# A change to a kernel

A Trainium2 kernel in Tile for eight cores. Each change is traced through the code before it is run; then its result is given, and at the end why.

## The inputs

From the reference program:

~~~python
kernel_name = 'mk_seq_preln_d1_jaxref_r8_70b0e6'
~~~

The reference program's inputs, by name, type and shape, before any split over the cores:

~~~text
L0_attn_x: bfloat16 [1, 1024, 256]
L0_attn_Wq: bfloat16 [256, 256]
L0_attn_bq: bfloat16 [256]
L0_attn_Wk: bfloat16 [256, 256]
L0_attn_bk: bfloat16 [256]
L0_attn_Wv: bfloat16 [256, 256]
L0_attn_bv: bfloat16 [256]
L0_attn_Wo: bfloat16 [256, 256]
L0_attn_bo: bfloat16 [256]
L0_ffn_gate_w: bfloat16 [256, 768]
L0_ffn_up_w: bfloat16 [256, 768]
L0_ffn_down_w: bfloat16 [768, 256]
L0_ffn_gate_scale: bfloat16 [768]
L0_ffn_up_scale: bfloat16 [768]
L0_ffn_down_scale: bfloat16 [256]
~~~

## The kernel

This version passes the check below.

~~~python
import numpy as np
import ml_dtypes
from contextlib import ExitStack
import concourse.bass as bass
from concourse import mybir
from concourse.libnrt import CoreAddress, get_dma_mask_from_physical, logical_to_physical_core_id
BF = mybir.dt.bfloat16
F32 = mybir.dt.float32
I16 = mybir.dt.int16
ALU = mybir.AluOpType
ACTF = mybir.ActivationFunctionType
NORM2_MAX = 240.0 ** 2
G8 = [list(range(8))]
ALL8 = ("core_a", "core_b", "hbm")
NH, E, FI = 16, 256, 768
def input_shard_spec():
    return {"L0_attn_x": (None, ALL8, None)}
def _const_tables():
    hm = np.zeros((128, 8, 128), np.float32)
    for p in range(128):
        hm[p, p // 16] = 1.0
    d = np.arange(128) % 16
    theta = np.power(10000.0, -(d // 2 * 2).astype(np.float64) / 16.0).astype(np.float32)
    sign = np.where(d % 2 == 0, -1.0, 1.0)
    slot = np.arange(128)
    per = []
    for r in range(8):
        mask = (slot[:, None] <= 8 * np.arange(16)[None, :] + r).astype(np.float64)
        ang = ((128 * r + slot)[None, :].astype(np.float32) * theta[:, None]).astype(np.float64)
        per.append(np.concatenate([np.cos(ang), np.sin(ang) * sign[:, None], mask], axis=1))
    b = lambda a: a.astype(ml_dtypes.bfloat16)
    cen = (np.eye(256) - 1.0 / 256).reshape(2, 128, 256).transpose(1, 0, 2).reshape(128, 512)
    shm = np.where(np.arange(1031)[None, :] - 7 <= 8 * slot[:, None], 0.0, -1e30)
    return b(shm), b(np.concatenate([hm.reshape(128, 1024), cen], axis=1)), b(np.concatenate(per, axis=0))
def kernel(tc, ins, outs):
    nc = tc.nc
    out = outs[0]
    shm_np, hm_np, tab_np = _const_tables()
    shm_d = nc.inline_tensor(shm_np, name="shifted_mask")
    hm_d = nc.inline_tensor(hm_np, name="head_tab")
    tab_d = nc.inline_tensor(tab_np, name="core_tab")
    V, S, P, G, SP = nc.vector, nc.scalar, nc.tensor, nc.gpsimd, nc.sync
    with ExitStack() as st:
        sb = st.enter_context(tc.sbuf_pool(name="sb", bufs=1))
        ps = st.enter_context(tc.psum_pool(name="ps", bufs=1))
        T = lambda shape, dt, name: sb.tile(shape, dt, name=name)
        B = lambda bank, shape, dt, name, off=0: ps.tile(shape, dt, name=name, offset=2048 * bank + off)
        st.enter_context(tc.manual_schedule())
        x_sb = T([128, E], BF, "x_sb"); xb = T([128, E], BF, "xb"); xs = T([128, 258], BF, "xs"); xq_sb = T([128, 258], BF, "xq_sb"); bob = T([128, E], BF, "bob")
        tab = T([128, 272], BF, "tab"); ident = T([128, 128], BF, "ident"); hmc = T([128, 1536], BF, "hmc")
        hmx = hmc[:, 0:1024].rearrange("p (h q) -> p h q", h=8)
        cen = hmc[:, 1024:1536].rearrange("p (t e) -> p t e", t=2)
        wk = T([128, 2, E], BF, "wk"); wq = T([128, 2, E], BF, "wq")
        wv = T([128, 2, E], BF, "wv"); wo = T([128, 2, E], BF, "wo")
        brow = T([128, 3, E], BF, "brow"); brs = T([128, 2, E], BF, "brs"); scl = T([128, 384], BF, "scl"); uscol = T([128, 1], BF, "uscol"); usb = T([128, 1], F32, "usb")
        fw = T([128, 768], BF, "fw")
        wt = lambda n: ins[n][:, :].rearrange("(t p) e -> p t e", p=128)
        row = lambda n: ins[n][:].rearrange("(o f) -> o f", o=1)
        V.memset(brow[:], 0.0)
        SP.dma_start(out=x_sb[:], in_=ins["L0_attn_x"][0])
        SP.dma_start(out=bob[:], in_=row("L0_attn_bo").broadcast_to([128, E]))
        S.dma_start(out=wq[:], in_=wt("L0_attn_Wq"))
        S.dma_start(out=wk[:], in_=wt("L0_attn_Wk"))
        for i, b in enumerate(("bq", "bk", "bv")):
            G.dma_start(out=brow[0:1, i, :], in_=row("L0_attn_" + b))
        pid = SP.partition_id()
        S.dma_start(out=wv[:], in_=wt("L0_attn_Wv"))
        SP.dma_start(out=tab[:], in_=tab_d[bass.ds(pid * 128, 128), :])
        SP.dma_start(out=hmc[:], in_=hm_d[:, :])
        SP.dma_start(out=wo[:], in_=wt("L0_attn_Wo"))
        ti = SP.snap(pid * 3 // 4)
        SP.dma_start(out=fw[:, 0:256].rearrange("p (k c) -> p k c", k=2), in_=wt("L0_ffn_gate_w").rearrange("p k (t c) -> t p k c", t=6)[bass.ds(ti, 1)].rearrange("o p k c -> (o p) k c"))
        SP.dma_start(out=fw[:, 256:512].rearrange("p (k c) -> p k c", k=2), in_=wt("L0_ffn_up_w").rearrange("p k (t c) -> t p k c", t=6)[bass.ds(ti, 1)].rearrange("o p k c -> (o p) k c"))
        SP.dma_start(out=fw[:, 512:768], in_=ins["L0_ffn_down_w"][bass.ds(ti * 128, 128), :])
        SP.dma_start(out=scl[:, 0:128], in_=row("L0_ffn_gate_scale")[:, bass.ds(ti * 128, 128)].broadcast_to([128, 128]))
        SP.dma_start(out=uscol[:], in_=ins["L0_ffn_up_scale"][bass.ds(ti * 128, 128)].rearrange("(f o) -> f o", o=1))
        SP.dma_start(out=scl[:, 128:384], in_=row("L0_ffn_down_scale").broadcast_to([128, E]))
        mask = tab[:, 256:272]
        negm = T([128, 1024], BF, "negm")
        dz = T([128, 512], BF, "dz"); V.memset(dz[:], 0.0)
        mhalf = T([128, 1], F32, "mhalf"); V.memset(mhalf[:], -0.5)
        dum = T([128, 1], F32, "dum")
        S.activation(dum[:], mhalf[:], ACTF.Exp)
        avg = T([128, 1], BF, "avg"); V.memset(avg[:], 1.0 / E)
        onef = T([128, 128], BF, "onef"); V.memset(onef[:], 1.0)
        ones = onef[0:1, :]
        G.affine_select(out=ident[:], in_=onef[:], compare_op=ALU.is_equal, fill=0.0, base=0, pattern=[[-1, 128]], channel_multiplier=1)
        vp = T([128, NH, 17], BF, "vp")
        V.memset(vp[:, :, 16:17], 1.0)
        Pt = [T([128, 8, 128], BF, "P%d" % R) for R in range(8)]
        V.memset(Pt[4][:, :, 0:64], 0.0)
        V.memset(brs[:], 0.0)
        for R in (1, 2, 3):
            V.memset(Pt[R][:, :, 0:16 * R], 0.0)
        dmy = B(7, [128, 512], F32, "dmy")
        def spin(n, w=512, d=None):
            for _ in range(n):
                P.matmul((d or dmy)[:, 0:w], lhsT=dz[:, 0:128], rhs=dz[:, 0:w], start=True, stop=True)
        def ln_stats(src, nm):
            stt = T([128, 6], F32, nm + "s"); mv = T([128, 2], F32, nm + "mv")
            ve = T([128, 1], F32, nm + "ve"); rs = T([128, 1], F32, nm + "rs")
            V.bn_stats(stt[:], src)
            V.bn_aggr(mv[:], stt[:])
            V.tensor_scalar(ve[:], mv[:, 1:2], 1e-5, None, ALU.add)
            G.tensor_tensor(rs[:], ve[:], mhalf[:], ALU.pow)
            return mv, rs
        def ln_apply(dst, src, st_):
            V.tensor_scalar(dst, src, st_[0][:, 0:1], st_[1][:], ALU.subtract, ALU.mult)
        swp = lambda ap: ap.rearrange("p (i s) -> p i s", s=2)[:, :, ::-1]
        def w_transpose(p, w, t):
            for k in range(2):
                P.transpose(p[:, k, :], w[:, t, k * 128:(k + 1) * 128], ident[:])
        def bias_mm(p, bi, half):
            for s in range(2):
                P.matmul(p[:, s, :], lhsT=(brs if s else brow)[:, bi, half * 128:half * 128 + 128], rhs=onef[:], start=(s == 0), stop=False, skip_group_check=True)
        def proj(p, wT, half):
            for s in range(2):
                for k in range(2):
                    P.matmul(p[:, s, :], lhsT=wT[half][s][:, k, :], rhs=xnT[:, k, :], start=False, stop=(k == 1), skip_group_check=True)
        kg = [T([128, 8, 128], BF, "kg%d" % i) for i in range(2)]
        qg = [T([128, 128], BF, "qg%d" % i) for i in range(2)]
        vg = T([128, 8, NH * 17], BF, "vg")
        gug = T([128, 8, 512], BF, "gug"); o1g = T([128, 8, 256], BF, "o1g"); dng = T([128, 8, E], BF, "dng")
        ng = T([128, 8, 32], BF, "ng")
        ccm = tc.collective(replica_groups=G8, shared_outs=[xq_sb[:], kg[0][0:64], kg[0][64:128], qg[0][:], qg[1][:], kg[1][:], vg[:], ng[:], gug[:], o1g[:], dng[:]], sems=8)
        cc = ccm.__enter__()
        sems = cc.sems
        arriving = {}
        def bcast(i, dst, src, **kw):
            inc, dsts = arriving.get(i, (0, []))
            arriving[i] = (inc + cc.remote_dma_broadcast_einops(dst, src, remote_sem=sems[i], **kw), dsts + [dst])
        def acquire(i):
            cc.wait_inc(sems[i], arriving[i][0], acquire=arriving[i][1])
        wTs = {n: [[T([128, 2, 128], BF, "%sT%d%d" % (n, t, s)) for s in range(2)] for t in range(2)] for n in ("wq", "wk")}
        def evac_half(n, t, p):
            S.copy(wTs[n][t][0][:], p[:])
            S.copy(wTs[n][t][1][:].rearrange("p k (i s) -> p k i s", s=2), p[:].rearrange("p k (i s) -> p k i s", s=2)[:, :, :, ::-1])
        spin(5)
        stk = ln_stats(x_sb[:], "lnk")
        xn = T([128, E], BF, "xn"); xnT = T([128, 2, 128], BF, "xnT")
        for R in (7, 6):
            G.memset(Pt[R][:, :, 0:16 * R], 0.0)
        ln_apply(xn[:], x_sb[:], stk)
        V.tensor_copy(brs[0:1].rearrange("p k (i s) -> p (k i) s", s=2), swp(brow[0:1, 0:2, :].rearrange("p k f -> p (k f)")))
        pwT = [B(i, [128, 2, 128], BF, "pw%d" % i) for i in range(4)]
        wl = (("wq", 0, wq), ("wk", 0, wk), ("wq", 1, wq), ("wk", 1, wk))
        def w_prep(i):
            n, t, w = wl[i]
            w_transpose(pwT[i], w, t)
            evac_half(n, t, pwT[i])
        w_prep(0)
        spin(1, 256)
        w_prep(1)
        w_prep(2)
        pq = [B(4, [128, 2, 128], F32, "pq0"), B(0, [128, 2, 128], F32, "pq1")]
        pk = [B(5, [128, 2, 128], F32, "pk0"), B(1, [128, 2, 128], F32, "pk1")]
        xp = B(6, [128, 2, 128], BF, "xp")
        for k in range(2):
            P.transpose(xp[:, k, :], xn[:, k * 128:(k + 1) * 128], ident[:])
        sxb = T([128, 1], F32, "sxb"); mxb = T([128, 1], F32, "mxb")
        V.scalar_tensor_tensor(xb[:], x_sb[:], 1.0, bob[:], ALU.mult, ALU.add, accum_out=sxb[:])
        V.tensor_copy(xnT[:], xp[:])
        V.tensor_scalar(mxb[:], sxb[:], 1.0 / E, None, ALU.mult)
        V.tensor_scalar(xs[:, 0:256], xb[:], mxb[:], None, ALU.subtract)
        V.tensor_copy(xs[:, 256:258], mxb[:].broadcast_to([128, 2]))
        bcast(0, xq_sb[:], xs[:], rearrange="R (c S) f -> S (R c) f", sizes={"c": 16, "S": 8})
        fe = T([128, 768], BF, "fe"); fq = T([128, 768], BF, "fq")
        w_prep(3)
        bias_mm(pq[0], 0, 0)
        kT = [T([128, 128], BF, "kT%d" % i) for i in range(2)]
        qs = [T([128, 8, 16], BF, "qs%d" % i) for i in range(2)]
        t_ = {}
        def rmul(p, nm):
            t_[nm] = T([128, 2, 128], BF, "r" + nm)
            V.tensor_tensor(t_[nm][:], p[:], tab[:, 0:256].rearrange("p (s q) -> p s q", s=2), ALU.mult)
        def radd(dst, nm):
            r = (lambda ap: ap.rearrange("p (c s) -> p c s", s=8)) if nm[0] == "q" else (lambda ap: ap)
            V.tensor_tensor(dst, r(t_[nm][:, 0, :]), r(t_[nm][:, 1, :]), ALU.add)
        A2A = dict(rearrange="R p (S c) -> S p (R c)", sizes={"S": 8, "c": 16})
        qbd = [[T([128, 4, 128], BF, "qbd%d%d" % (i, g)) for g in range(2)] for i in range(2)]
        def expand(half, hgs=(0, 1), parts=(slice(0, 128),)):
            for hg in hgs:
                for c in parts:
                    V.tensor_tensor(qbd[half][hg][:, :, c], qg[half][:, c].unsqueeze(1).broadcast_to([128, 4, c.stop - c.start]), hmx[:, 4 * hg:4 * hg + 4, c], ALU.mult)
        proj(pq[0], wTs["wq"], 0)
        rmul(pq[0], "q0")
        bias_mm(pk[0], 1, 0)
        proj(pk[0], wTs["wk"], 0)
        rmul(pk[0], "k0")
        radd(qs[0][:].rearrange("p s c -> p c s"), "q0")
        radd(kT[0][:], "k0")
        bcast(1, qg[0][:], qs[0][:].rearrange("p s c -> p (s c)"), **A2A)
        for i, rows in enumerate((slice(0, 64), slice(64, 128))):
            bcast(2 + i, kg[0][rows], kT[0][rows, :], repeat="R p f -> S p R f")
        wvT = T([128, 2, E], BF, "wvT"); woc = T([128, 2, 258], BF, "woc")
        pwv = B(6, [128, 2, 2, 128], BF, "pwv")
        for t in range(2):
            w_transpose(pwv[:, t], wv, t)
        S.copy(wvT[:].rearrange("p k (t f) -> p t k f", t=2), pwv[:])
        bias_mm(pq[1], 0, 1)
        bias_mm(pk[1], 1, 1)
        proj(pq[1], wTs["wq"], 1)
        rmul(pq[1], "q1")
        proj(pk[1], wTs["wk"], 1)
        rmul(pk[1], "k1")
        acquire(1)
        expand(0, (0,), (slice(64, 128), slice(0, 64)))
        expand(0, (1,))
        pwc = B(6, [128, 2, E], F32, "pwc")
        pv = B(7, [128, 258], F32, "pv")
        P.matmul(pv[:, 0:256], lhsT=onef[:], rhs=brow[:, 2, :], start=True, stop=False, skip_group_check=True)
        for k in range(2):
            P.matmul(pv[:, 0:256], lhsT=xnT[:, k, :], rhs=wvT[:, k, :], start=False, stop=(k == 1), skip_group_check=True)
        for k in range(2):
            for t in range(2):
                P.matmul(pv[:, 256 + k:257 + k], lhsT=wo[:, t, k * 128:(k + 1) * 128], rhs=avg[:], start=False, stop=True, skip_group_check=True)
        for k in range(2):
            for t in range(2):
                P.matmul(pwc[:, k, :], lhsT=wo[:, t, k * 128:(k + 1) * 128], rhs=cen[:, t, :], start=(t == 0), stop=(t == 1))
        S.copy(vp[:, :, 0:16], pv[:, 0:256].rearrange("p (h d) -> p h d", d=16))
        S.copy(woc[:, :, 0:256], pwc[:])
        V.tensor_copy(woc[:, :, 256], pv[:, 256:258])
        G.memset(Pt[5][:, :, 0:80], 0.0)
        bcast(0, vg[:], vp[:].rearrange("p h d -> p (h d)"), repeat="R p f -> S p R f")
        radd(qs[1][:].rearrange("p s c -> p c s"), "q1")
        radd(kT[1][:], "k1")
        bcast(0, qg[1][:], qs[1][:].rearrange("p s c -> p (s c)"), **A2A)
        bcast(7, kg[1][:], kT[1][:], repeat="R p f -> S p R f")
        nm = T([128, 160], BF, "nm"); okf = T([128, 128], BF, "okf")
        G.memset(nm[:, 32:160], 0.0)
        G.memset(okf[:], 0.0)
        nrm = T([128, 32], BF, "nrm"); sq = [T([128, 128], BF, "sq%d" % i) for i in range(4)]
        for i, v in enumerate((kT[0][:], kT[1][:], qs[0][:].rearrange("p s c -> p (s c)"), qs[1][:].rearrange("p s c -> p (s c)"))):
            G.tensor_tensor(sq[i][:], v, v, ALU.mult)
        V.tensor_scalar(fe[:].bitcast(I16), fw[:].bitcast(I16), 0x7F80, None, ALU.bitwise_and)
        V.tensor_scalar(fe[:], fe[:], 2.0 ** -6, 24.0, ALU.max, ALU.mult)
        G.tensor_copy(usb[:], uscol[:])
        po = [B(6, [128, 8, 17], F32, "po0"), None]
        f2 = lambda t: t[:, 0:256].rearrange("p (k c) -> p k c", k=2)
        round_ops = [
            lambda: V.tensor_tensor(fw[:], fw[:], fe[:], ALU.add),
            lambda: (G.tensor_tensor(fw[:, 0:256], fw[:, 0:256], fe[:, 0:256], ALU.subtract),
                     G.tensor_tensor(fq[:, 256:512], fw[:, 256:512], fe[:, 256:512], ALU.subtract),
                     G.tensor_tensor(fw[:, 512:768], fw[:, 512:768], fe[:, 512:768], ALU.subtract)),
            lambda: V.tensor_tensor(f2(fq), f2(fw), scl[:, 0:128].unsqueeze(1).broadcast_to([128, 2, 128]), ALU.mult),
            lambda: V.scalar_tensor_tensor(fq[:, 512:768], fw[:, 512:768], usb[:], scl[:, 128:384], ALU.mult, ALU.mult),
        ]
        chunks = [(0, c) for c in ((4,), (0,), (1, 7), (2, 6), (3, 5))] + [(1, c) for c in ((0,), (1, 7), (2, 6), (3, 5), (4,))]
        SLB = (4, 2, 0)
        wocT = T([128, 2, 128], BF, "wocT"); o1w = T([128, 256], BF, "o1w")
        def woc_transposed():
            pt = B(7, [128, 2, 128], F32, "pwocT")
            for k in range(2):
                for t in range(2):
                    P.matmul(pt[:, k, :], lhsT=cen[:, t, k * 128:(k + 1) * 128], rhs=wo[:, t, 128:256], start=(t == 0), stop=(t == 1))
            V.tensor_copy(wocT[:], pt[:])
        def o1_weights():
            pt = B(7, [128, 256], F32, "po1w")
            for u in range(2):
                for k in range(2):
                    P.matmul(pt[:, u * 128:u * 128 + 128], lhsT=wocT[:, k, :], rhs=fq[:, u * 256 + k * 128:u * 256 + (k + 1) * 128], start=(k == 0), stop=(k == 1))
            V.tensor_copy(o1w[:], pt[:])
        sviews = {}
        def smm(c):
            half, Rs = chunks[c]
            one = Rs == (4,)
            Sp = B(SLB[c % 3], [128, 2, 256 if one else 512], F32, "S%d" % c)
            off = 0
            views = []
            for R in Rs:
                w = 128 - 16 * R
                for hg in range(2):
                    P.matmul(Sp[:, hg, off:off + 4 * w].rearrange("p (h q) -> p h q", h=4), lhsT=kg[half][:, R, :],
                             rhs=qbd[half][hg][:, :, 16 * R:], start=c != 9 or hg == 0, stop=True, skip_group_check=c == 9)
                for hg in range(2 if c == 9 else 0):
                    P.matmul(Sp[:, hg, off:off + 4 * w].rearrange("p (h q) -> p h q", h=4)[:, :, 0:16], lhsT=ident[:], rhs=mneg[:], start=False, stop=True, skip_group_check=True)
                views.append((R, Sp[:, :, off:off + 4 * w].rearrange("p g (h q) -> p g h q", h=4)))
                off += 4 * w
            sviews[c] = views
        def smm_split(c, hg):
            R, rows = chunks[c][1][0], slice(0, 128 if hg else 64)
            w = 128 - 16 * R
            Sp = B(SLB[c] + hg, [128, 4, w], F32, "S%d%d" % (c, hg))
            P.matmul(Sp[:], lhsT=kg[0][rows, R, :], rhs=qbd[0][hg][rows, :, 16 * R:], start=True, stop=True)
            sviews[c, hg] = Sp
        def exps_split(c, hg):
            R = chunks[c][1][0]
            S.activation(Pt[R][:, 4 * hg:4 * hg + 4, 16 * R:], sviews[c, hg][:], ACTF.Exp, scale=0.25)
        def exps(c):
            for R, v in sviews[c]:
                S.activation(Pt[R][:, :, 16 * R:].rearrange("p (g h) q -> p g h q", g=2), v, ACTF.Exp, scale=0.25)
        def masks(c):
            for R in chunks[c][1]:
                dg = Pt[R][:, :, 16 * R:16 * R + 16]
                V.tensor_tensor(dg, dg, mask.unsqueeze(1).broadcast_to([128, 8, 16]), ALU.mult)
        def scores(c):
            smm(c); exps(c); masks(c)
        def pvs(c):
            half, Rs = chunks[c]
            for R in Rs:
                for h in range(8):
                    P.matmul(po[half][:, h, :], lhsT=Pt[R][:, h, :], rhs=vg[:, R, (half * 8 + h) * 17:(half * 8 + h + 1) * 17],
                             start=c % 5 == 0 and h == 0, stop=True, skip_group_check=True)
        oT = T([128, 2, 128], BF, "oT")
        def safe_attention():
            sm = T([128, 1024], F32, "sm"); pb = T([128, 1024], BF, "pb"); pbT = T([128, 8, 128], BF, "pbT")
            rm = T([128, 1], F32, "rm"); nb = T([128, 1], F32, "nb")
            for half in range(2):
                pof = pgb[3][:, 0:136].rearrange("p (h d) -> p h d", h=8)
                P.matmul(pgb[3][:, 0:136], lhsT=dz[:, 0:128], rhs=dz[:, 0:136], start=True, stop=True)
                for h in range(8):
                    for b in range(2):
                        P.matmul(pgb[1 + b][:], lhsT=qbd[half][h // 4][:, h % 4, :],
                                 rhs=kg[half][:, 4 * b:4 * b + 4, :].rearrange("p r k -> p (r k)"), start=True, stop=True)
                    for b in range(2):
                        V.tensor_tensor(sm[:, 512 * b:512 * b + 512], pgb[1 + b][:], negm[:, 512 * b:512 * b + 512], ALU.add)
                    V.tensor_reduce(rm[:], sm[:], mybir.AxisListType.X, ALU.max)
                    V.tensor_scalar(nb[:], rm[:], -0.25, None, ALU.mult)
                    S.activation(pb[:], sm[:], ACTF.Exp, bias=nb[:], scale=0.25)
                    ptf = pgb[0][:].bitcast(BF).rearrange("p (r k) -> p r k", r=8)
                    for R in range(8):
                        P.transpose(ptf[:, R, :], pb[:, 128 * R:128 * R + 128], ident[:])
                    V.tensor_copy(pbT[:], ptf)
                    for R in range(8):
                        P.matmul(pof[:, h, :], lhsT=pbT[:, R, :], rhs=vg[:, R, (half * 8 + h) * 17:(half * 8 + h + 1) * 17],
                                 start=False, stop=True, skip_group_check=True)
                rd = T([128, 8], F32, "rdf%d" % half); on = T([128, 8, 16], BF, "onf%d" % half)
                V.reciprocal(rd[:], pof[:, :, 16])
                V.tensor_tensor(on[:], pof[:, :, 0:16], rd[:].unsqueeze(2).broadcast_to([128, 8, 16]), ALU.mult)
                opf = pgb[0][:, 0:64].bitcast(BF)
                P.transpose(opf, on[:].rearrange("p h d -> p (h d)"), ident[:])
                V.tensor_copy(oT[:, half, :], opf)
            for i in (None, 0, 1):
                if i != 1:
                    x1c(i)
                x1cc(i)
            h_copy()
            for g in range(4):
                gu_base(g)
                gu_o1(g)
            stats()
        def normalise(half):
            rd = T([128, 8], F32, "rd%d" % half); on = T([128, 8, 16], BF, "on%d" % half)
            V.reciprocal(rd[:], po[half][:, :, 16])
            V.tensor_tensor(on[:], po[half][:, :, 0:16], rd[:].unsqueeze(2).broadcast_to([128, 8, 16]), ALU.mult)
            return on
        def o_transpose(half, on):
            P.transpose(op[half], on[:].rearrange("p h d -> p (h d)"), ident[:])
            V.tensor_copy(oT[:, half, :], op[half])
        mneg = T([128, 4, 16], BF, "mneg")
        acquire(2)
        smm_split(0, 0)
        smm_split(1, 0)
        exps_split(0, 0)
        exps_split(1, 0)
        acquire(3)
        smm_split(0, 1)
        smm_split(1, 1)
        exps_split(0, 1)
        exps_split(1, 1)
        smm(2)
        exps(2)
        masks(0)
        round_ops[0]()
        round_ops[1]()
        woc_transposed()
        smm(3)
        exps(3)
        masks(1)
        smm(4)
        exps(4)
        acquire(0)
        expand(1, (0,))
        masks(2)
        expand(1, (1,))
        pvs(0)
        pvs(1)
        pn = B(7, [128, 32], F32, "pn")
        for i in range(4):
            P.matmul(pn[:, 8 * i:8 * i + 8], lhsT=sq[i][:], rhs=hmx[:, :, 0], start=True, stop=True)
        V.tensor_copy(nrm[:], pn[:])
        bcast(4, ng[:], nrm[:], repeat="R p f -> S p R f")
        round_ops[2]()
        bcast(5, gug[:], fq[:, 0:512], repeat="R p f -> S p R f")
        pvs(2)
        acquire(7)
        smm(5)
        exps(5)
        masks(3)
        o1_weights()
        bcast(5, o1g[:], o1w[:], repeat="R p f -> S p R f")
        smm(6)
        exps(6)
        masks(4)
        acquire(4)
        nmx = T([16, 2], F32, "nmx"); thr = T([16, 1], F32, "thr")
        flag = T([1, 1], mybir.dt.int32, "flag")
        G.memset(thr[:], NORM2_MAX)
        G.tensor_scalar(mneg[:], mask.unsqueeze(1).broadcast_to([128, 4, 16]), 1.0, 1e30, ALU.subtract, ALU.mult)
        V.tensor_reduce(nm[:, 0:32], ng[:].rearrange("p r c -> p c r"), mybir.AxisListType.X, ALU.max)
        round_ops[3]()
        bcast(6, dng[:], fq[:, 512:768], repeat="R p f -> S p R f")
        pvs(3)
        smm(7)
        exps(7)
        ptn = B(7, [128, 2, 128], BF, "ptn")
        for i in range(2):
            P.transpose(ptn[:, i, :], nm[:, 16 * i:16 * i + 128], ident[:])
        V.tensor_reduce(nmx[:], ptn[0:16], mybir.AxisListType.X, ALU.max)
        V.scalar_tensor_tensor(okf[0:16, 0:1], nmx[:, 0:1], nmx[:, 1:2], thr[:], ALU.mult, ALU.is_le)
        masks(5)
        pvs(4)
        smm(8)
        exps(8)
        pfl = B(7, [128, 1], F32, "pfl")
        P.matmul(pfl[:], lhsT=okf[:], rhs=onef[:, 0:1], start=True, stop=True)
        smm(9)
        masks(6)
        V.tensor_copy(flag[:], pfl[0:1])
        on0 = normalise(0)
        po[1] = B(7, [128, 8, 17], F32, "po1")
        t6 = B(6, [128, 512], F32, "t6")
        op = [t6[:, 256:320].bitcast(BF), t6[:, 320:384].bitcast(BF)]
        pvs(5)
        masks(7)
        acquire(5)
        acquire(6)
        ccm.__exit__(None, None, None)
        yg = T([128, 8, E], BF, "yg")
        cc2 = st.enter_context(tc.collective(replica_groups=G8, shared_outs=[yg[:]], sems=3))
        exps(9)
        pcc = B(3, [128, 512], F32, "pcc")
        b5 = B(5, [128, 256], F32, "b5")
        pc = b5[:, 0:256].rearrange("p (k c) -> p k c", k=2)
        pw = [t6[:, 0:128], None]
        def x1c(half):
            for k in range(2):
                cols = slice(k * 128, k * 128 + 128)
                if half is None:
                    P.matmul(pc[:, k, :], lhsT=xq_sb[:, cols], rhs=ident[:], start=k == 0, stop=True, skip_group_check=True)
                else:
                    P.matmul(pc[:, k, :], lhsT=woc[:, half, cols], rhs=oT[:, half, :], start=False, stop=True, skip_group_check=True)
        def x1cc(half):
            if half is None:
                P.matmul(pcc[:, 1:258], lhsT=ident[:], rhs=xq_sb[:, 0:257], start=True, stop=True, skip_group_check=True)
            else:
                P.matmul(pcc[:, 1:258], lhsT=oT[:, half, :], rhs=woc[:, half, 0:257], start=False, stop=True, skip_group_check=True)
        hT = T([128, 2, 128], BF, "hT")
        slots = (slice(0, 3, 2), slice(3, 5), slice(6, 7), slice(7, 8))
        width = (2, 2, 1, 1)
        tbank = (2, 0, 1, 4)
        pgb = [B(bank, [128, 512], F32, "pgu%d" % g) for g, bank in enumerate(tbank)]
        cols = (slice(0, 256), slice(256, 512), slice(0, 128), slice(128, 256))
        pgu = [[pgb[2 * u + g // 2][:, cols[g]].rearrange("p (n c) -> p n c", c=128) for u in range(2)] for g in range(4)]
        sq2 = T([128, 257], BF, "sq2"); ve2 = T([128, 1], F32, "ve2"); rs2 = T([128, 1], F32, "rs2")
        us = [T([128, 4 - 2 * g, 128], BF, "us%d" % g) for g in range(2)]
        uv = (us[0][:, 0:2], us[0][:, 2:4], us[1][:, 0:1], us[1][:, 1:2])
        xd = T([128, E], BF, "xd"); xs1 = T([128, E], F32, "xs1")
        def u_copy(g):
            V.tensor_copy(us[g][:].rearrange("p n c -> p (n c)"), pgb[2 + g][:, 0:512 - 256 * g])
        mz = T([128, 1], F32, "mz")
        def x1_scaled():
            V.tensor_copy(mz[:], pcc[:, 257:258])
            S.activation(xs1[:], pcc[:, 1:257], ACTF.Identity, bias=mz[:])
            G.tensor_scalar(xd[:], xs1[:], rs2[:], ve2[:], ALU.mult, ALU.mult)
        def y_start():
            for c in range(2):
                P.matmul(pw[c], lhsT=ident[:], rhs=xd[:, 128 * c:128 * c + 128], start=True, stop=True, skip_group_check=True)
        def h_copy():
            V.tensor_copy(hT[:], pc)
        def gu_base(g, ks=(0, 1), us=(0, 1)):
            for k in ks:
                for u in us:
                    P.matmul(pgu[g][u], lhsT=hT[:, k, :], rhs=gug[:, slots[g], u * 256 + k * 128:u * 256 + (k + 1) * 128], start=(k == 0 and g % 2 == 0), stop=True, skip_group_check=True)
        def gu_o1(g, us=(0, 1)):
            for u in us:
                P.matmul(pgu[g][u], lhsT=oT[:, 1, :], rhs=o1g[:, slots[g], u * 128:u * 128 + 128], start=False, stop=True, skip_group_check=True)
        def stats():
            S.activation(sq2[:], pcc[:, 0:257], ACTF.Square, scale=1.0 / 16, accum_out=ve2[:])
            G.tensor_tensor(rs2[:], ve2[:], mhalf[:], ALU.pow)
        V.memset(pcc[:, 0:1], (256 * 1e-5) ** 0.5)
        pvs(6)
        o_transpose(0, on0)
        x1c(None)
        pvs(7)
        x1c(0)
        masks(8)
        h_copy()
        V.memset(negm[0:1, 0:1], 0.0)
        for i, rows in enumerate((slice(0, 64), slice(64, 96), slice(96, 128))):
            SP.dma_start(out=negm[rows], in_=shm_d[rows, bass.ds(7 - pid, 1024)])
        pvs(8)
        pvs(9)
        x1cc(None)
        x1cc(0)
        gu_base(0)
        on1 = normalise(1)
        S.activation(dum[:], mhalf[:], ACTF.Silu)
        o_transpose(1, on1)
        gu_base(1)
        x1cc(1)
        stats()
        gu_o1(0)
        gu_o1(1)
        gu_base(2, (0, 1), (1,))
        gu_base(3, (0, 1), (1,))
        for g in (2, 3):
            gu_o1(g, (1,))
        gu_base(2, (0, 1), (0,))
        gu_base(3, (0, 1), (0,))
        for g in (2, 3):
            gu_o1(g, (0,))
        pw[1] = B(7, [128, 128], F32, "pwb")[:]
        fl = nc.values_load(flag[:], engines=[mybir.EngineType.PE, mybir.EngineType.Activation, mybir.EngineType.DVE, mybir.EngineType.Pool], min_val=0, max_val=16)
        y = T([128, E], BF, "y")
        def ffn(x):
            sgs, pfs = [], []
            def act(g):
                sg = T([128, width[g], 128], BF, "sg%d" % g + x); f = T([128, width[g], 128], BF, "f%d" % g + x)
                S.activation(sg[:], pgu[g][0], ACTF.Silu, scale=rs2[:])
                V.tensor_tensor(f[:], uv[g], sg[:], ALU.mult)
                sgs.append(f)
            def f_transpose(g):
                n = width[g]
                pf = (b5, pgb[2], pcc, pgb[3])[g][:, 0:64 * n].bitcast(BF).rearrange("p (n c) -> p n c", n=n); fT = T([128, n, 128], BF, "fT%d" % g + x)
                for t in range(n):
                    P.transpose(pf[:, t, :], sgs[g][:, t, :], ident[:])
                (V.tensor_copy if g % 2 else S.copy)(fT[:], pf)
                pfs.append(fT)
            def down(g):
                wd = dng[:, slots[g], :]
                for t in range(width[g]):
                    for c in range(2):
                        P.matmul(pw[c], lhsT=pfs[g][:, t, :], rhs=wd[:, t, 128 * c:128 + 128 * c], start=False, stop=True, skip_group_check=True)
            x1_scaled()
            u_copy(0)
            u_copy(1)
            act(0)
            act(1)
            act(2)
            act(3)
            f_transpose(0)
            y_start()
            f_transpose(1)
            f_transpose(2)
            f_transpose(3)
            down(0)
            down(1)
            down(2)
            down(3)
            V.tensor_scalar(y[:, 0:128], pw[0], rs2[:], None, ALU.mult)
            S.activation(y[:, 128:256], pw[1], ACTF.Copy, scale=rs2[:])
        with tc.If(fl < 16, preferred_fallthrough_block=False) as cmp:
            safe_attention()
            ffn("s")
        with cmp.Else():
            ffn("f")
        cut = (0, 48, 96, 128)
        eng = mybir.EngineType
        for arm in tc.SwitchCoreId([eng.Pool, eng.SP], n=512):
            rank = arm.logical % 8
            phys = [logical_to_physical_core_id(arm.logical - rank + r, arm.node_id_4) for r in range(8)]
            if rank:
                to = CoreAddress.from_physical(phys[0])
                for a in range(3):
                    rows = slice(cut[a], cut[a + 1])
                    cc2.remote_dma(yg[rows, rank, :], y[rows, :], remote_sem=cc2.sems[a], pid=to.pnc, routing_id=to.rid,
                                   dma_engine_mask=get_dma_mask_from_physical(phys[rank], phys[0]))
            else:
                cc2.wait_entry_barrier(synchronizes=[yg[:]])
                own = out[0].rearrange("(j r) e -> j r e", r=8)
                SP.dma_start(out=own[:, 0, :], in_=y[:])
                n = sum(get_dma_mask_from_physical(p, phys[0]).bit_count() for p in phys[1:])
                for a in range(3):
                    rows = slice(cut[a], cut[a + 1])
                    cc2.wait_inc(cc2.sems[a], n, acquire=[yg[rows]])
                    SP.dma_start(out=own[rows, 1:8, :], in_=yg[rows, 1:8, :])
~~~

## The check

Each version is built for the chip and then run in the instruction-level simulator with its race detector on. The run must end, and the outputs must be finite and agree with the reference within bounds. A version can fail by a data race, a semaphore race, a deadlock, NaN or inf, wrong values, a read of memory that it has not written, or a refusal by the build. The simulator fills memory that was never written with NaN and refuses most reads of bytes that still belong to an earlier tile. Tile gives a tile its slot at its first write; tiles of one tag take their slots in the order in which the code first writes them, while other ready work may be reordered; a deadlock over slots is found when the kernel is built.

## Change 1, to the kernel above

~~~diff
--- before.py
+++ after.py
@@ -218,7 +218,6 @@
             for t in range(2):
                 P.matmul(pwc[:, k, :], lhsT=wo[:, t, k * 128:(k + 1) * 128], rhs=cen[:, t, :], start=(t == 0), stop=(t == 1))
         S.copy(vp[:, :, 0:16], pv[:, 0:256].rearrange("p (h d) -> p h d", d=16))
-        S.copy(woc[:, :, 0:256], pwc[:])
         V.tensor_copy(woc[:, :, 256], pv[:, 256:258])
         G.memset(Pt[5][:, :, 0:80], 0.0)
         bcast(0, vg[:], vp[:].rearrange("p h d -> p (h d)"), repeat="R p f -> S p R f")
@@ -233,9 +232,11 @@
         for i, v in enumerate((kT[0][:], kT[1][:], qs[0][:].rearrange("p s c -> p (s c)"), qs[1][:].rearrange("p s c -> p (s c)"))):
             G.tensor_tensor(sq[i][:], v, v, ALU.mult)
         V.tensor_scalar(fe[:].bitcast(I16), fw[:].bitcast(I16), 0x7F80, None, ALU.bitwise_and)
+        V.tensor_copy(woc[:, :, 0:256], pwc[:])
         V.tensor_scalar(fe[:], fe[:], 2.0 ** -6, 24.0, ALU.max, ALU.mult)
         G.tensor_copy(usb[:], uscol[:])
-        po = [B(6, [128, 8, 17], F32, "po0"), None]
+        b6 = B(6, [128, 512], F32, "b6"); m7 = B(7, [128, 512], F32, "m7")
+        po = [b6[:, 136 * i:136 * i + 136].rearrange("p (h d) -> p h d", h=8) for i in range(2)]
         f2 = lambda t: t[:, 0:256].rearrange("p (k c) -> p k c", k=2)
         round_ops = [
             lambda: V.tensor_tensor(fw[:], fw[:], fe[:], ALU.add),
@@ -249,11 +250,11 @@
         SLB = (4, 2, 0)
         wocT = T([128, 2, 128], BF, "wocT"); o1w = T([128, 256], BF, "o1w")
         def woc_transposed():
-            pt = B(7, [128, 2, 128], F32, "pwocT")
+            pt = m7[:, 0:256].rearrange("p (k c) -> p k c", k=2)
             for k in range(2):
                 for t in range(2):
                     P.matmul(pt[:, k, :], lhsT=cen[:, t, k * 128:(k + 1) * 128], rhs=wo[:, t, 128:256], start=(t == 0), stop=(t == 1))
-            V.tensor_copy(wocT[:], pt[:])
+            return pt
         def o1_weights():
             pt = B(7, [128, 256], F32, "po1w")
             for u in range(2):
@@ -361,12 +362,12 @@
         smm(2)
         exps(2)
         masks(0)
+        masks(1)
         round_ops[0]()
         round_ops[1]()
-        woc_transposed()
+        pwocT = woc_transposed()
         smm(3)
         exps(3)
-        masks(1)
         smm(4)
         exps(4)
         acquire(0)
@@ -375,11 +376,12 @@
         expand(1, (1,))
         pvs(0)
         pvs(1)
-        pn = B(7, [128, 32], F32, "pn")
+        pn = m7[:, 256:288]
         for i in range(4):
             P.matmul(pn[:, 8 * i:8 * i + 8], lhsT=sq[i][:], rhs=hmx[:, :, 0], start=True, stop=True)
-        V.tensor_copy(nrm[:], pn[:])
+        V.tensor_copy(nrm[:], pn)
         bcast(4, ng[:], nrm[:], repeat="R p f -> S p R f")
+        V.tensor_copy(wocT[:], pwocT)
         round_ops[2]()
         bcast(5, gug[:], fq[:, 0:512], repeat="R p f -> S p R f")
         pvs(2)
@@ -387,10 +389,10 @@
         smm(5)
         exps(5)
         masks(3)
+        smm(6)
+        exps(6)
         o1_weights()
         bcast(5, o1g[:], o1w[:], repeat="R p f -> S p R f")
-        smm(6)
-        exps(6)
         masks(4)
         acquire(4)
         nmx = T([16, 2], F32, "nmx"); thr = T([16, 1], F32, "thr")
@@ -412,16 +414,25 @@
         pvs(4)
         smm(8)
         exps(8)
+        smm(9)
+        masks(6)
+        on0 = normalise(0)
+        b5 = B(5, [128, 256], F32, "b5")
+        pc = b5[:, 0:256].rearrange("p (k c) -> p k c", k=2)
+        def x1c(half):
+            for k in range(2):
+                cols = slice(k * 128, k * 128 + 128)
+                if half is None:
+                    P.matmul(pc[:, k, :], lhsT=xq_sb[:, cols], rhs=ident[:], start=k == 0, stop=True, skip_group_check=True)
+                else:
+                    P.matmul(pc[:, k, :], lhsT=woc[:, half, cols], rhs=oT[:, half, :], start=False, stop=True, skip_group_check=True)
+        x1c(None)
+        pvs(5)
         pfl = B(7, [128, 1], F32, "pfl")
         P.matmul(pfl[:], lhsT=okf[:], rhs=onef[:, 0:1], start=True, stop=True)
-        smm(9)
-        masks(6)
         V.tensor_copy(flag[:], pfl[0:1])
-        on0 = normalise(0)
-        po[1] = B(7, [128, 8, 17], F32, "po1")
-        t6 = B(6, [128, 512], F32, "t6")
-        op = [t6[:, 256:320].bitcast(BF), t6[:, 320:384].bitcast(BF)]
-        pvs(5)
+        t7 = B(7, [128, 512], F32, "t7")
+        op = [t7[:, 256:320].bitcast(BF), t7[:, 320:384].bitcast(BF)]
         masks(7)
         acquire(5)
         acquire(6)
@@ -430,16 +441,7 @@
         cc2 = st.enter_context(tc.collective(replica_groups=G8, shared_outs=[yg[:]], sems=3))
         exps(9)
         pcc = B(3, [128, 512], F32, "pcc")
-        b5 = B(5, [128, 256], F32, "b5")
-        pc = b5[:, 0:256].rearrange("p (k c) -> p k c", k=2)
-        pw = [t6[:, 0:128], None]
-        def x1c(half):
-            for k in range(2):
-                cols = slice(k * 128, k * 128 + 128)
-                if half is None:
-                    P.matmul(pc[:, k, :], lhsT=xq_sb[:, cols], rhs=ident[:], start=k == 0, stop=True, skip_group_check=True)
-                else:
-                    P.matmul(pc[:, k, :], lhsT=woc[:, half, cols], rhs=oT[:, half, :], start=False, stop=True, skip_group_check=True)
+        pw = [None, t7[:, 0:128]]
         def x1cc(half):
             if half is None:
                 P.matmul(pcc[:, 1:258], lhsT=ident[:], rhs=xq_sb[:, 0:257], start=True, stop=True, skip_group_check=True)
@@ -481,7 +483,6 @@
         V.memset(pcc[:, 0:1], (256 * 1e-5) ** 0.5)
         pvs(6)
         o_transpose(0, on0)
-        x1c(None)
         pvs(7)
         x1c(0)
         masks(8)
@@ -510,7 +511,7 @@
         gu_base(3, (0, 1), (0,))
         for g in (2, 3):
             gu_o1(g, (0,))
-        pw[1] = B(7, [128, 128], F32, "pwb")[:]
+        pw[0] = b6[:, 384:512]
         fl = nc.values_load(flag[:], engines=[mybir.EngineType.PE, mybir.EngineType.Activation, mybir.EngineType.DVE, mybir.EngineType.Pool], min_val=0, max_val=16)
         y = T([128, E], BF, "y")
         def ffn(x):
~~~

### Trace

1. Hunks in order.
 (a) `S.copy(woc[:, :, 0:256], pwc[:])` is removed.
 (b) The same copy returns as `V.tensor_copy`, between the two `fe` operations. `po0` becomes a view of `b6` (bank 6), with both halves at columns 0:136 and 136:272. `m7` covers bank 7.
 (c) `woc_transposed` writes `m7[:, 0:256]` and returns the view.
 (d) `masks(1)` moves ahead of the rounding operations.
 (e) `pn` is `m7[:, 256:288]`, and the `wocT` copy follows the `nrm` broadcast.
 (f) `smm(6)` and `exps(6)` move ahead of `o1_weights()`.
 (g) `smm(9)`, `masks(6)`, `normalise(0)`, `b5`, `x1c(None)` and `pvs(5)` now precede `pfl`. `t7` (bank 7) replaces `t6` and holds `op`.
 (h) `pw[1]` is `t7[:, 0:128]`. The old `b5` and `x1c` definitions go.
 (i) The later `x1c(None)` call goes.
 (j) `pw[0]` is `b6[:, 384:512]`.

2. Hunks (a) and (b), `pwc`. It is a full bank 6 tile, 2 x 256 fp32. The PE fills both k halves, and the Vector engine now reads it as [128, 2, 256] into bf16 `woc`. A Vector read of PSUM with one input and an SBUF output is legal. Is bank 6 overwritten before this read? The next writer of bank 6 is `pvs(0)` through `b6`, traced later, so it waits on the release of `pwc`. The first reader of `woc` is `x1c(0)`, far later; column 256 is still written from `pv`. The copy waits only for PE work already issued, and the Vector queue ahead of it waits for the `fw` loads, so there is no cycle.

3. Bank 6 accumulation bits. The start flag is `start=c % 5 == 0 and h == 0`. In `pvs(0)`, head 0 clears the bank's bits and overwrites columns 0:17; heads 1 to 7 find clear bits and overwrite. `pvs(1)` to `pvs(4)` add. `pvs(5)`, c=5, head 0 now clears the bits of the same bank, `po[0]` included. Does `po[0]` still need adding? Its chunks are 0 to 4, and `pvs(4)` precedes. The Trainium skill's page on PSUM says that `first_mm` clears bits and not data, so the sums stay intact. `po[1]` heads 1 to 7 then find clear bits and overwrite; `pvs(6)` to `pvs(9)` accumulate.

4. Is `po[0]` read while `pvs(5)` writes bank 6? `on0 = normalise(0)` is traced before `pvs(5)`, both through the one tile `b6`, and Tile serializes same-bank accesses of two engines within a tensor. The PE holds `pvs(5)` for the Vector reads. Those reads wait for `pvs(4)` and for `masks(6)`, which needs `exps(6)`; none waits for `pfl`. No cycle results.

5. Do transposes disturb `po[1]`? A 2-byte transpose clears its bank's bits. `o_transpose(0, on0)` falls between `pvs(6)` and `pvs(7)`, while `po[1]` is accumulating in bank 6. `op` is `t7[:, 256:320].bitcast(BF)`, in bank 7: 64 fp32 words hold 128 bf16 values, pairs aligned. Bank 6 keeps its bits. Had `op` stayed in bank 6, the sum would have broken; the move to `t7` is what closes this.

6. Bank 7 through time. `pv` is read by `S.copy(vp...)` and `V.tensor_copy(woc[:, :, 256]...)`. Then `m7` takes `pwocT`: k=0 with t=0,1, then k=1, whose start clears bits while the k=0 values stand. `pn` writes columns 256:288 with four `start=True` matmuls, disjoint from 0:256; nothing adds to `pwocT` afterwards. The Vector engine reads `pn`, then `pwocT` into `wocT`, matching [128, 2, 128]. The next tile is `po1w`, after every read of `m7`. Then come `ptn`, `pfl` and `t7`, each first written after the previous one's last read is traced: `nmx` for `ptn`, `flag` for `pfl`. No remaining line refers to `m7`.

7. `wocT` before use: it is copied before `round_ops[2]()`, and `o1_weights()` comes later. `fq[:, 0:256]` is written by `round_ops[2]`, `fq[:, 256:512]` by `round_ops[1]`. Written in time.

8. Score banks. `SLB=(4,2,0)`. Chunk 6 uses banks 4 and 5, previously chunk 3, read by `exps(3)`. `Pt[1]` and `Pt[7]` were consumed by `pvs(2)`, which stands before `smm(5)`. Moving chunk 6 ahead of `o1_weights` therefore changes no dependency. Chunk 9 has `one` true, so 2 x 256 fp32 is exactly bank 4. Its `mneg` is written on GpSimd before `smm(7)`, so the moved call reads written bytes.

9. `b5` sits in bank 5, last used by chunk 6. `exps(6)` is traced before `x1c(None)`, so the release is tracked. `x1c(None)` has k=0 start, k=1 overwriting on clear bits; chunk 9's starts lie in bank 4 and chunks 7 and 8 in banks 2, 3, 0, 1. Nothing clears bank 5 before `x1c(0)` adds. This closes without dependence on timing.

10. Is `xq_sb` landed for the earlier `x1c(None)`? Its broadcast is on index 0, and `acquire(0)` waits for the total of index 0 with `xq_sb` in its list; that call stands before `expand(1, (0,))`. The read needs nothing from `ccm.__exit__`. `safe_attention` also calls `x1c`, resolved when called; the function is defined by then, and it uses `oT`, which is created earlier.

11. `masks(1)`, c=1: `Pt[0]` diagonal needs `exps_split(1,0)` and `(1,1)`, both already issued. `pvs(1)` follows. Correct. `masks(6)` follows `exps(6)`; `pvs(6)` follows it.

12. Output accumulators. `pw[0]` in bank 6 and `pw[1]` in bank 7. `y_start` begins each with `start=True`, one per bank. At that point `po[1]` has been read by `normalise(1)` and `op[1]` copied by `o_transpose(1, on1)`. `down` adds with `start=False`; the `f_transpose` outputs lie in `b5`, `pgb[2]`, `pcc`, `pgb[3]`, that is banks 5, 1, 3, 4, so they clear neither bank. Is `pw[0]` still `None` when used? `pw[0] = b6[:, 384:512]` stands before `ffn` is called, and `safe_attention` does not use `pw`.

13. Live tiles at the end: `b6`, `t7`, `b5`, `pcc`, `pgb` on banks 6, 7, 5, 3, 2, 0, 1, 4. No two overlap, and no later `B(6, ...)` or `B(7, ...)` remains. Column ranges in `b6`: 0:272 and 384:512, within 512.

14. Semaphores: the broadcasts keep their order 4, 5, 5, 6, and each index is acquired after its last broadcast. `acquire(5)` still follows both of its sources.

15. Weighing: no operand is illegal, no bytes are read before being written, and no start flag cuts a live sum. The riskiest new access is `pvs(5)` clearing bank 6 beside `po[0]`; `on0 = normalise(0)` ahead of it closes that. What remains uncertain is the builder's handling of views of one tile. The forecast is a pass.

Verdict before the run: it passes the check (chance of passing: 88 in 100).

### Result

The version passed the check.

## Why change 1 passed

A near version was refused by the build:

~~~text
AssertionError: offset=15360 for "pn" in pool "ps" must be at least 0 and a multiple of 2048, the PSUM bank size
~~~

From that version to this one:

~~~diff
--- before.py
+++ after.py
@@ -236,5 +236,6 @@
         V.tensor_scalar(fe[:], fe[:], 2.0 ** -6, 24.0, ALU.max, ALU.mult)
         G.tensor_copy(usb[:], uscol[:])
-        po = [B(6, [128, 8, 17], F32, "po0"), None]
+        b6 = B(6, [128, 512], F32, "b6"); m7 = B(7, [128, 512], F32, "m7")
+        po = [b6[:, 136 * i:136 * i + 136].rearrange("p (h d) -> p h d", h=8) for i in range(2)]
         f2 = lambda t: t[:, 0:256].rearrange("p (k c) -> p k c", k=2)
         round_ops = [
@@ -250,5 +251,5 @@
         wocT = T([128, 2, 128], BF, "wocT"); o1w = T([128, 256], BF, "o1w")
         def woc_transposed():
-            pt = B(7, [128, 2, 128], F32, "pwocT")
+            pt = m7[:, 0:256].rearrange("p (k c) -> p k c", k=2)
             for k in range(2):
                 for t in range(2):
@@ -376,10 +377,10 @@
         pvs(0)
         pvs(1)
-        pn = B(7, [128, 32], F32, "pn", 1024)
+        pn = m7[:, 256:288]
         for i in range(4):
             P.matmul(pn[:, 8 * i:8 * i + 8], lhsT=sq[i][:], rhs=hmx[:, :, 0], start=True, stop=True)
-        V.tensor_copy(nrm[:], pn[:])
+        V.tensor_copy(nrm[:], pn)
         bcast(4, ng[:], nrm[:], repeat="R p f -> S p R f")
-        V.tensor_copy(wocT[:], pwocT[:])
+        V.tensor_copy(wocT[:], pwocT)
         round_ops[2]()
         bcast(5, gug[:], fq[:, 0:512], repeat="R p f -> S p R f")
@@ -427,5 +428,4 @@
                     P.matmul(pc[:, k, :], lhsT=woc[:, half, cols], rhs=oT[:, half, :], start=False, stop=True, skip_group_check=True)
         x1c(None)
-        po[1] = B(6, [128, 8, 17], F32, "po1", 544)
         pvs(5)
         pfl = B(7, [128, 1], F32, "pfl")
@@ -512,5 +512,5 @@
         for g in (2, 3):
             gu_o1(g, (0,))
-        pw[0] = B(6, [128, 128], F32, "pwa")[:]
+        pw[0] = b6[:, 384:512]
         fl = nc.values_load(flag[:], engines=[mybir.EngineType.PE, mybir.EngineType.Activation, mybir.EngineType.DVE, mybir.EngineType.Pool], min_val=0, max_val=16)
         y = T([128, E], BF, "y")
~~~

In the near version `pn = B(7, [128, 32], F32, "pn", 1024)` asks for offset 2048·7 + 1024 = 15360, which is 7.5 banks. The message states the rule: a `ps` tile's offset must be a multiple of 2048. The build stopped there. `po[1] = B(6, [128, 8, 17], F32, "po1", 544)` would give 12832, also off the rule; not run.

This version shares a bank by slicing one tile that starts on it: `b6` and `m7`, with `pn = m7[:, 256:288]` and `po` at columns 0:136 and 136:272.

Sharing could break sums, since by the PSUM skill page a matmul with `first_mm` clears the written bits of the whole bank in the quadrants it writes, though not the data. In bank 7, `pwocT` is complete before `pn`'s four starts. In bank 6, `pvs(5)` starts afresh after `pvs(4)` ended `po[0]`, and `on0 = normalise(0)` is traced before it on the same tile `b6`, so Tile orders that Vector read against the PE writes. The 2-byte transposes, which also clear bits, go to `t7` in bank 7 while `po[1]` accumulates in bank 6. The simulator pass settles nothing about the chip; that argument rests on the page.

The trace in hindsight. Steps 3 to 5 hold for the sums: `po[0]` is complete before `pvs(5)` clears bank 6, and `op` lies in bank 7. No step checked the rule that refused the near version, that each `ps` tile must start on a bank; here every `B(...)` call leaves `off` at 0. One false wording, step 10: "`acquire(0)` waits for the total of index 0". The call only declares the coming count; this core's later accesses to the listed buffers wait, and `xq_sb` is listed, so `x1c(None)` is still covered. Recounted as right: 2 x 256 fp32 fills 2048 bytes, chunk 6 uses banks 4 and 5, chunk 9 bank 4. The doubt in step 15, views of one tile, is settled for the build and the simulator.

To carry over. When a change puts two PSUM values into one bank, check that the tile itself starts at a multiple of 2048 bytes and that the values are slices of it, then that no later start or 2-byte transpose in that bank falls inside a sum still being accumulated.
